# Expert phase: order of the transposes, unpacking copies, down projections and gate scaling across tiles on the tensor and vector engines

A Trainium2 kernel in raw Bass, reviewed for correctness before it was run.

## The reference

~~~python
import numpy as np
import jax
import jax.numpy as jnp
def _softmax(x, axis=-1):
    return jax.nn.softmax(x, axis=axis)
def _gelu(x):
    return jax.nn.gelu(x, approximate=True)
def _silu(x):
    return jax.nn.silu(x)
def _sigmoid(x):
    return jax.nn.sigmoid(x)
def _layernorm(x, axis=-1, eps=1e-05):
    m = jnp.mean(x, axis=axis, keepdims=True)
    v = jnp.var(x, axis=axis, keepdims=True)
    return (x - m) / jnp.sqrt(v + eps)
def _scatter_add(tgt, idx, src, axis=0):
    return tgt.at[idx].add(src)
def _segment_sum(src, seg, n):
    return jax.ops.segment_sum(src, seg, n)
kernel_name = 'mk_decoder_preln_d1_seqx_r4_4040d3'
def setup_inputs(seed: int=0):
    np.random.seed(seed)
    _w = jnp.asarray
    def _rec_inputs():
        import jax
        import jax.numpy as jnp
        _rk = jax.random.key(seed)
        x = -0.0002928 + 1 * jax.random.normal(jax.random.fold_in(_rk, 1), (16, 128, 256), jnp.float32)
        _lenS = 128 - jax.random.randint(jax.random.fold_in(_rk, 7), (16,), 0, max(1, 128 // 4) + 1, jnp.int32)
        _lenS2 = 128 - jax.random.randint(jax.random.fold_in(_rk, 8), (16,), 0, max(1, 128 // 4) + 1, jnp.int32)
        _ctx_1024P = jax.random.normal(jax.random.fold_in(_rk, 11), (16, 16, 256), jnp.float32)
        _ctx_1024c = jax.random.dirichlet(jax.random.fold_in(_rk, 511), 0.3 * jnp.ones((16,), jnp.float32), (16, 128))
        _ctx_1024t = jnp.einsum('bsk,bkd->bsd', _ctx_1024c, _ctx_1024P)
        _ctx_1024t = _ctx_1024t * jax.lax.rsqrt(jnp.mean(jnp.square(_ctx_1024t)) + 1e-12) * 0.953939
        ctx_1024 = -1.39393e-06 + 0.999914 * (_ctx_1024t + 0.3 * jax.random.normal(jax.random.fold_in(_rk, 611), (16, 128, 256), jnp.float32))
        return (x, ctx_1024)
    x, ctx_1024 = _rec_inputs()
    def _L0_attn_setup():
        import jax, jax.numpy as jnp
        import numpy as np
        def _rope_cos_sin(m, d, dtype=jnp.float32):
            i = jnp.arange(d // 2, dtype=dtype)
            theta = jnp.power(jnp.asarray(10000.0, dtype), -2.0 * (i - 1.0) / d)
            pos = jnp.arange(m, dtype=dtype)
            ang = pos[:, None] * theta[None, :]
            return (jnp.cos(ang), jnp.sin(ang))
        def _rotate(t, cos, sin):
            te = t[..., 0::2]
            to = t[..., 1::2]
            re = te * cos + to * sin
            ro = -te * sin + to * cos
            return jnp.stack((re, ro), axis=-1).reshape(t.shape)
        key = jax.random.key(seed)
        k1, k2, k3, k4 = jax.random.split(key, 4)
        b, m, d = (4, 512, 256)
        scale = 1.0 / np.sqrt(d)
        return {'x': jax.random.normal(k1, (b, m, d), dtype=jnp.float32), 'w_q': jax.random.normal(k2, (d, d), dtype=jnp.float32) * scale, 'w_k': jax.random.normal(k3, (d, d), dtype=jnp.float32) * scale, 'w_v': jax.random.normal(k4, (d, d), dtype=jnp.float32) * scale}
    _L0_attn_all = _L0_attn_setup()
    _L0_attn_in = {k: v for k, v in _L0_attn_all.items() if k in ('w_q', 'w_k', 'w_v')}
    del _L0_attn_all
    def _L0_xattn_setup():
        import jax, jax.numpy as jnp
        import numpy as np
        B, L, D_MODEL = (2, 512, 256)
        HEADS, DH, K = (8, 128, 64)
        DILATIONS = np.array([1, 1, 2, 2, 4, 4, 8, 8], dtype=np.int32)
        key = jax.random.key(seed)
        ks = jax.random.split(key, 8)
        s_in = 1.0 / np.sqrt(D_MODEL)
        s_c = 1.0 / np.sqrt(HEADS * DH)
        return {'query': jax.random.normal(ks[0], (B, L, D_MODEL), dtype=jnp.float32), 'key': jax.random.normal(ks[1], (B, L, D_MODEL), dtype=jnp.float32), 'value': jax.random.normal(ks[2], (B, L, D_MODEL), dtype=jnp.float32), 'Wq': jax.random.uniform(ks[3], (HEADS, DH, D_MODEL), minval=-s_in, maxval=s_in), 'bq': jnp.zeros((HEADS, DH), dtype=jnp.float32), 'Wk': jax.random.uniform(ks[4], (HEADS, DH, D_MODEL), minval=-s_in, maxval=s_in), 'bk': jnp.zeros((HEADS, DH), dtype=jnp.float32), 'Wv': jax.random.uniform(ks[5], (HEADS, DH, D_MODEL), minval=-s_in, maxval=s_in), 'bv': jnp.zeros((HEADS, DH), dtype=jnp.float32), 'Wc': jax.random.uniform(ks[6], (D_MODEL, HEADS * DH), minval=-s_c, maxval=s_c), 'bc': jnp.zeros((D_MODEL,), dtype=jnp.float32)}
    _L0_xattn_all = _L0_xattn_setup()
    _L0_xattn_in = {k: v for k, v in _L0_xattn_all.items() if k in ('Wq', 'bq', 'Wk', 'bk', 'Wv', 'bv', 'Wc', 'bc')}
    del _L0_xattn_all
    def _L0_ffn_setup():
        import jax, jax.numpy as jnp
        import numpy as np
        B, F, D, H, E, K = (4, 512, 256, 512, 8, 2)
        key = jax.random.key(seed)
        ks = jax.random.split(key, 9)
        sc = lambda k, shape, fan_in: jax.random.normal(k, shape, jnp.float32) * fan_in ** (-0.5)
        return {'x': jax.random.normal(ks[0], (B, F, D), jnp.float32), 'rw1': sc(ks[1], (D, D), D), 'rb1': jnp.zeros((D,), jnp.float32), 'rw2': sc(ks[2], (D, E), D), 'rb2': jnp.zeros((E,), jnp.float32), 'ew1': sc(ks[3], (E, D, H), D), 'eb1': jnp.zeros((E, H), jnp.float32), 'ew2': sc(ks[4], (E, H, D), H), 'eb2': jnp.zeros((E, D), jnp.float32)}
    _L0_ffn_all = _L0_ffn_setup()
    _L0_ffn_in = {k: v for k, v in _L0_ffn_all.items() if k in ('rw1', 'rb1', 'rw2', 'rb2', 'ew1', 'eb1', 'ew2', 'eb2')}
    del _L0_ffn_all
    return {'x': x, 'ctx_1024': ctx_1024, 'L0_attn_w_q': _L0_attn_in['w_q'], 'L0_attn_w_k': _L0_attn_in['w_k'], 'L0_attn_w_v': _L0_attn_in['w_v'], 'L0_xattn_Wq': _L0_xattn_in['Wq'], 'L0_xattn_bq': _L0_xattn_in['bq'], 'L0_xattn_Wk': _L0_xattn_in['Wk'], 'L0_xattn_bk': _L0_xattn_in['bk'], 'L0_xattn_Wv': _L0_xattn_in['Wv'], 'L0_xattn_bv': _L0_xattn_in['bv'], 'L0_xattn_Wc': _L0_xattn_in['Wc'], 'L0_xattn_bc': _L0_xattn_in['bc'], 'L0_ffn_rw1': _L0_ffn_in['rw1'], 'L0_ffn_rb1': _L0_ffn_in['rb1'], 'L0_ffn_rw2': _L0_ffn_in['rw2'], 'L0_ffn_rb2': _L0_ffn_in['rb2'], 'L0_ffn_ew1': _L0_ffn_in['ew1'], 'L0_ffn_eb1': _L0_ffn_in['eb1'], 'L0_ffn_ew2': _L0_ffn_in['ew2'], 'L0_ffn_eb2': _L0_ffn_in['eb2']}
def reference(x, ctx_1024, L0_attn_w_q, L0_attn_w_k, L0_attn_w_v, L0_xattn_Wq, L0_xattn_bq, L0_xattn_Wk, L0_xattn_bk, L0_xattn_Wv, L0_xattn_bv, L0_xattn_Wc, L0_xattn_bc, L0_ffn_rw1, L0_ffn_rb1, L0_ffn_rw2, L0_ffn_rb2, L0_ffn_ew1, L0_ffn_eb1, L0_ffn_ew2, L0_ffn_eb2):
    import jax
    import jax.numpy as jnp
    def _L0_attn_ref(x, w_q, w_k, w_v):
        import jax, jax.numpy as jnp
        import numpy as np
        def _rope_cos_sin(m, d, dtype=jnp.float32):
            i = jnp.arange(d // 2, dtype=dtype)
            theta = jnp.power(jnp.asarray(10000.0, dtype), -2.0 * (i - 1.0) / d)
            pos = jnp.arange(m, dtype=dtype)
            ang = pos[:, None] * theta[None, :]
            return (jnp.cos(ang), jnp.sin(ang))
        def _rotate(t, cos, sin):
            te = t[..., 0::2]
            to = t[..., 1::2]
            re = te * cos + to * sin
            ro = -te * sin + to * cos
            return jnp.stack((re, ro), axis=-1).reshape(t.shape)
        b, m, d = x.shape
        q = jnp.einsum('bmd,ed->bme', x, w_q)
        k = jnp.einsum('bmd,ed->bme', x, w_k)
        v = jnp.einsum('bmd,ed->bme', x, w_v)
        cos, sin = _rope_cos_sin(m, d, x.dtype)
        q_rot = _rotate(q, cos, sin)
        k_rot = _rotate(k, cos, sin)
        scores = jnp.einsum('bqd,bkd->bqk', q_rot, k_rot) / jnp.sqrt(jnp.asarray(d, x.dtype))
        causal = jnp.tril(jnp.ones((m, m), dtype=bool))
        scores = jnp.where(causal[None], scores, jnp.asarray(-jnp.inf, scores.dtype))
        attn = jax.nn.softmax(scores, axis=-1)
        return jnp.einsum('bqk,bkd->bqd', attn, v)
    def _L0_xattn_ref(query, key, value, Wq, bq, Wk, bk, Wv, bv, Wc, bc):
        import jax, jax.numpy as jnp
        import numpy as np
        B, L, D_MODEL = (2, 512, 256)
        HEADS, DH, K = (8, 128, 64)
        DILATIONS = np.array([1, 1, 2, 2, 4, 4, 8, 8], dtype=np.int32)
        Lq = query.shape[-2]
        q = jnp.einsum('bld,hed->bhle', query, Wq) + bq[:, None, :]
        k = jnp.einsum('bld,hed->bhle', key, Wk) + bk[:, None, :]
        v = jnp.einsum('bld,hed->bhle', value, Wv) + bv[:, None, :]
        offsets = jnp.arange(K) - (K - 1) // 2
        dil = jnp.asarray(DILATIONS)
        idx = jnp.arange(Lq)[None, :, None] + offsets[None, None, :] * dil[:, None, None]
        valid = (idx >= 0) & (idx < Lq)
        idxc = jnp.clip(idx, 0, Lq - 1)
        gather = jax.vmap(lambda xh, ih: xh[:, ih], in_axes=(1, 0), out_axes=1)
        k_win = gather(k, idxc)
        v_win = gather(v, idxc)
        scores = jnp.einsum('bhld,bhlkd->bhlk', q, k_win)
        scores = jnp.where(valid[None], scores, jnp.asarray(-1000000000.0, scores.dtype))
        attn = jax.nn.softmax(scores, axis=-1)
        out = jnp.einsum('bhlk,bhlkd->bhld', attn, v_win)
        out = out.transpose(0, 2, 1, 3).reshape(out.shape[0], Lq, HEADS * DH)
        return out @ Wc.T + bc
    def _L0_ffn_ref(x, rw1, rb1, rw2, rb2, ew1, eb1, ew2, eb2):
        import jax, jax.numpy as jnp
        import numpy as np
        B, F, D, H, E, K = (4, 512, 256, 512, 8, 2)
        b, f, d = x.shape
        t = x.reshape(b * f, d)
        logits = jax.nn.silu(t @ rw1 + rb1) @ rw2 + rb2
        vals, idx = jax.lax.top_k(logits, K)
        rows = jnp.arange(t.shape[0])[:, None]
        masked = jnp.full_like(logits, -jnp.inf).at[rows, idx].set(vals)
        w = jax.nn.softmax(masked, axis=1)
        eh = jax.nn.silu(jnp.einsum('td,edh->teh', t, ew1) + eb1[None])
        eo = jnp.einsum('teh,ehd->ted', eh, ew2) + eb2[None]
        y = t + jnp.einsum('te,ted->td', w, eo)
        return y.reshape(b, f, d)
    x = x + _L0_attn_ref(_layernorm(x, axis=-1), L0_attn_w_q, L0_attn_w_k, L0_attn_w_v)
    x = x + _L0_xattn_ref(_layernorm(x, axis=-1), ctx_1024, ctx_1024, L0_xattn_Wq, L0_xattn_bq, L0_xattn_Wk, L0_xattn_bk, L0_xattn_Wv, L0_xattn_bv, L0_xattn_Wc, L0_xattn_bc)
    x = x + _L0_ffn_ref(_layernorm(x, axis=-1), L0_ffn_rw1, L0_ffn_rb1, L0_ffn_rw2, L0_ffn_rb2, L0_ffn_ew1, L0_ffn_eb1, L0_ffn_ew2, L0_ffn_eb2)
    return x
_drawn_inputs = setup_inputs
def setup_inputs(seed=0):
    import zlib
    import numpy as np
    out = dict(_drawn_inputs(seed))
    spreads = {'L0_xattn_bq': (0.0, 0.1),
     'L0_xattn_bk': (0.0, 0.8),
     'L0_xattn_bv': (0.0, 0.1),
     'L0_xattn_bc': (0.0, 0.1),
     'L0_ffn_rb1': (0.0, 0.1),
     'L0_ffn_rb2': (0.0, 0.1),
     'L0_ffn_eb1': (0.0, 0.386),
     'L0_ffn_eb2': (0.0, 0.1)}
    factors = {}
    for name, (base, spread) in spreads.items():
        noise = np.random.default_rng([zlib.crc32(name.encode()), seed]).standard_normal(out[name].shape)
        drawn = base * np.exp(spread * noise) if base else spread * noise
        out[name] = jnp.asarray(drawn.astype(out[name].dtype))
    for name, factor in factors.items():
        out[name] = (out[name] * factor).astype(out[name].dtype)
    return out
~~~

## The kernel before

This version passed the check below.

Parts that the change does not touch are left out, as marked.

~~~python
from contextlib import ExitStack
import numpy as np
import concourse.bass as bass
from concourse import mybir
F32 = mybir.dt.float32
F16 = mybir.dt.float16
BF16 = mybir.dt.bfloat16
U32 = mybir.dt.uint32
ALU = mybir.AluOpType
ACT = mybir.ActivationFunctionType
AX = mybir.AxisListType.X
P = 128
B, L, D = 16, 128, 256
GB = 4
G = B // GB
TOK = GB * L
KC = D // P
H, DH = 8, 128
DILATIONS = (1, 1, 2, 2, 4, 4, 8, 8)
WIN = 64
E, HID = 8, 512
EPS = 1e-5
NEG = -1e30
UP = 256.0
DOWN = 1.0 / (UP * UP)
ATTN_SCALE = DOWN * DOWN / float(D) ** 0.5
ROW = 2 * D + 2 * E
def bc(ap, shape):
    return ap.to_broadcast(shape)
def attention_phase(nc, keep, dram, debug_out=None):
    (x, ctxt, w1a, w2a, wca, xbias, bcd, rw1, rb1, rw2, rb2, consts) = dram
    base, eidx, gate, rows = keep
    with ExitStack() as ctx:
        def sb(name, shape, dt=F32):
            return ctx.enter_context(nc.sbuf_tensor(name, shape, dt))
        def bank(name):
            return ctx.enter_context(nc.psum_tensor(name, [P, 512], F32))
        def sem(name):
            return ctx.enter_context(nc.semaphore(name))
# ... lines 40 to 99 left out
        TPA, TPB, PJ, SC, OV, OP = 8, 7, 14, (7, 6), 12, 5
# ... lines 101 to 154 left out
        def _(pool):
# ... lines 156 to 185 left out
            power(1, 0)
            front(0, after=False)
            with pool.Fori(0, G - 1) as g:
                back(g, True)
                front(g + 1)
            back(G - 1, False)
        @block.scalar
        def _(act):
# ... lines 194 to 212 left out
            def project(g, kind):
                for j in range(0, 8, 2):
# ... lines 215 to 222 left out
                    if kind == 1:
                        copy(v2[:, j // 2, 0:512], pj0[:], DOWN).then_inc(pj_free[0], 1)
                    else:
                        act.activation(out, pj0[:], ACT.Identity, bias=b, scale=DOWN).then_inc(pj_free[0], 1)
            def back(g, more):
# ... lines 228 to 267 left out
            copy(ch[:], cg[:], UP).then_inc(c_hi, 1)
            front(0, after=False)
            for i, (q, src) in enumerate(((wk_in, wkf), (wv_in, wvf), (wq_in, wqf))):
                act.wait_ge(q, 16)
# ... lines 272 to 276 left out
            with act.Fori(0, G - 1) as g:
                back(g, True)
                front(g + 1)
                router(g, g + 2)
            back(G - 1, False)
            router(G - 1, G)
        @block.vector
        def _(dve):
# ... lines 285 to 307 left out
            def early(g, part, after=True):
# ... lines 309 to 311 left out
                elif part == 1:
                    normed(1, g, xg)
                else:
                    if after:
                        dve.wait_ge(tpB_full, TPB * (g - 1) + 3)
# ... lines 317 to 339 left out
            def project(g, kind, between):
                for j in range(1, 8, 2):
# ... lines 342 to 346 left out
                    elif kind == 2:
                        dve.tensor_scalar(qT[:, j, :], pj1[:], DOWN, bias[:, j:j + 1],
                                          ALU.mult, ALU.add).then_inc(pj_free[1], 1)
                    else:
                        dve.tensor_scalar(v2[:, j // 2, 512:1024], pj1[:], DOWN, None,
                                          ALU.mult).then_inc(pj_free[1], 1)
# ... lines 353 to 481 left out
            dve.scalar_tensor_tensor(out=w1l[:], in0=w1f, scalar=UP, in1=w1h[:], op0=ALU.mult,
                                     op1=ALU.subtract).then_inc(w1_lo, 1)
            early(0, 2, after=False)
            front(0, after=False)
            dve.tensor_copy(identb[:], ident)
            dve.tensor_copy(masks[:], cst[:, 2 * P:7 * P].rearrange("p (m k) -> p m k", m=5)).then_inc(ready, 1)
# ... lines 488 to 495 left out
            with dve.Fori(0, G - 1) as g:
                back(g, True)
                front(g + 1)
                router(g)
            back(G - 1, False)
            router(G - 1)
        @block.tensor
        def _(pe):
# ... lines 504 to 543 left out
            def project(g, kind):
                for j in range(8):
                    pe.wait_ge(pj_free[j % 2], PJ * g + 2 + 4 * kind + j // 2)
                    if kind == 1:
                        b, n0 = j // 2, 1024 + 512 * (j % 2)
                        last = three(pj[j % 2][:],
                                     lambda c: cTh[:, c, b * P:(b + 1) * P], lambda c: cTl[:, c, b * P:(b + 1) * P],
                                     lambda c: w2h[:, c, n0:n0 + 512], lambda c: w2l[:, c, n0:n0 + 512])
                    else:
                        n0 = 1024 * kind + P * j
                        src = (cTh, cTl) if kind == 0 else (xTh, xTl)
                        last = three(pj[j % 2][:],
                                     lambda c: w2h[:, c, n0:n0 + P], lambda c: w2l[:, c, n0:n0 + P],
                                     lambda c: src[0][:, c, :], lambda c: src[1][:, c, :])
                    last.then_inc(pj_full[j % 2], 1)
            def back(g):
# ... lines 560 to 562 left out
                for b in range(GB):
                    s = slice(b * P, (b + 1) * P)
                    for c in range(KC):
                        last = pe.matmul(sc0[:, s], qr[:, c, s], kr[:, c, s], start=False,
                                         stop=(c == KC - 1), skip_group_check=True)
                last.then_inc(sc_full[0], 1)
# ... lines 569 to 592 left out
                for n in range(8 + 4):
                    if n < 8:
# ... lines 595 to 601 left out
                        for i in range(4):
                            last = pe.matmul(sc[s][:, i * P:(i + 1) * P], qT[:, h0 + i, t], kT[:, h0 + i, t],
                                             start=False, stop=True, skip_group_check=True)
                        last.then_inc(sc_full[s], 1)
                    if 2 <= n < 10:
# ... lines 607 to 655 left out
            pe.wait_ge(w1_lo, 1)
            front(0, after=False)
            pe.wait_ge(ready, 2)
            pe.wait_ge(w2_hi, 3)
# ... lines 660 to 670 left out
SLOTS = 3
TILES = (B * L * 2 + E * (P - 1)) // P
SKIP = 8192
MC = HID // P
RW = ROW // 2
def expert_phase(nc, keep, dram, out):
    (ew1, eb1, ew2, eb2, disp) = dram
    base, eidx, rows, picked = keep
    with ExitStack() as ctx:
        def sb(name, shape, dt=F32):
            return ctx.enter_context(nc.sbuf_tensor(name, shape, dt))
        def bank(name):
            return ctx.enter_context(nc.psum_tensor(name, [P, 512], F32))
        def sem(name):
            return ctx.enter_context(nc.semaphore(name))
# ... lines 686 to 690 left out
        ones2 = sb("ones2", [2, P], F16)
        dc = sb("dc", [P, P + P + TILES + B + E * E + B + E + P])
        c0 = 0
        cols = []
        for n in (P, P, TILES, B, E * E, B, E, P):
            cols.append(dc[:, c0:c0 + n])
            c0 += n
        before, iota_p, iota_t, steps, less, token, iota8, ident = cols
        hot = sb("hot", [P, 2, B, E])
        both = sb("both", [P, B, E], F16)
        beforeh, onesh, identh = sb("beforeh", [P, P], F16), sb("onesh", [P, P], F16), sb("identh2", [P, P], F16)
        over = sb("over", [P, E, B])
        ntiles, mixed, first, last_t, first_s = (sb("ntiles", [P, E]), sb("mixed", [P, E, E]), sb("first", [P, E]),
                                                 sb("last_t", [P, E]), sb("first_s", [P, E]))
        count = sb("count", [P, E])
        place, placed = sb("place", [P, B, E]), sb("placed", [P, 2, B, E])
        slot, sloti = sb("slot", [P, 2 * B]), sb("sloti", [P, 2 * B], mybir.dt.int32)
        ti, ri = sb("ti", [P, 2 * B], mybir.dt.int32), sb("ri", [P, 2 * B], mybir.dt.int32)
        tf, rf = sb("tf", [P, 2 * B]), sb("rf", [P, 2 * B])
        hot_r = sb("hot_r", [P, 2 * B, P], F16)
        hot_t, pay = sb("hot_t", [P, 2 * B, TILES]), sb("pay", [P, 2 * B, TILES], F16)
        signed = sb("signed", [P, 2, B])
        inv, mag, size, isneg, iszero, dsum = (sb(n, [P, TILES]) for n in ("inv", "mag", "size", "isneg", "iszero", "dsum"))
        src_row, dst_row = sb("src_row", [P, TILES], U32), sb("dst_row", [P, TILES], U32)
        below, texp = sb("below", [P, TILES, E]), sb("texp", [P, TILES])
        texp_i = sb("texp_i", [P, TILES], mybir.dt.int32)
        got = [sb(f"got{s}", [P, RW], U32) for s in range(SLOTS)]
        xt = [sb(f"xt{s}", [P, 4, P], F16) for s in range(SLOTS)]
        gate = [sb(f"gate{s}", [P, 1]) for s in range(SLOTS)]
        hT = [sb(f"hT{s}", [P, MC, P]) for s in range(SLOTS)]
        ys = [sb(f"ys{s}", [P, D]) for s in range(SLOTS)]
        z0 = sb("z0", [P, 2, GB, D])
        z1 = sb("z1", [P, 2, GB, D])
        fin = sb("fin", [P, 2, GB, D])
        rank = bank("rank")
        table = bank("table")
        tp = rank
        hb = [bank(f"h{s}") for s in range(SLOTS)]
        yb = [table, bank("y1"), bank("y2")]
        upl_in = [sem(f"up_in{i}") for i in range(4)]
        (down_in, small_in, disp_in, b2_lo_in) = (sem(n) for n in ("down_in", "small_in", "disp_in", "b2_lo_in"))
        up_hi, up_lo, b2_hi, b2_lo = (sem(n) for n in ("up_hi", "up_lo", "b2_hi", "b2_lo"))
        chain = sem("chain")
        rank_full, table_full, idx_done, texp_done = (sem(n) for n in ("rank_full", "table_full", "idx_done", "texp_done"))
        gathered = [sem(f"gathered{s}") for s in range(SLOTS)]
        scattered = [sem(f"scattered{s}") for s in range(SLOTS)]
        tp_full, tp_free = sem("tp_full"), sem("tp_free")
        h_full, silu_done = sem("h_full"), sem("silu_done")
        y_full, y_free = sem("y_full"), sem("y_free")
        z_in, out_done = [sem("z_in0"), sem("z_in1")], [sem("out_done0"), sem("out_done1")]
        summed, fin_done = sem("summed"), sem("fin_done")
        hot_pool = sem("hot_pool")
        rows_w = rows
        picked_t = picked.rearrange("(k g b p) d -> k g p b d", k=2, b=GB, p=P)
        out_t = out.rearrange("(g b) p d -> g p b d", b=GB)
        block = ctx.enter_context(nc.Block())
        @block.sync
        def _(sp):
            sp.dma_start(dc[:], disp).then_inc(disp_in, 16)
            for i in range(4):
                sp.dma_start(up_f[:, 2 * i:2 * i + 2, :], ew1[:, 2 * i:2 * i + 2, :]).then_inc(upl_in[i], 16)
            sp.dma_start(b1[:], eb1).then_inc(small_in, 16)
            sp.dma_start(b2f[:], eb2.rearrange("(a e) d -> a (e d)", a=1).broadcast_to([2, E * D])).then_inc(small_in, 16)
            sp.dma_start(down[:].rearrange("p e m d -> p (e m d)"), ew2).then_inc(down_in, 16)
            sp.wait_ge(b2_lo, 1)
            sp.dma_start(b2h[1:2, :], b2l[1:2, :]).then_inc(b2_lo_in, 16)
            for s in range(SLOTS):
                sp.wait_ge(scattered[s], 16 * (TILES // SLOTS))
            for g in range(G):
                if g >= 2:
                    sp.wait_ge(fin_done, g - 1)
                sp.dma_start(z0[:, g % 2], picked_t[0, g]).then_inc(z_in[g % 2], 16)
                sp.dma_start(z1[:, g % 2], picked_t[1, g]).then_inc(z_in[g % 2], 16)
                if g >= 1:
                    sp.wait_ge(fin_done, g)
                    sp.dma_start(out_t[g - 1], fin[:, (g - 1) % 2]).then_inc(out_done[(g - 1) % 2], 16)
            sp.wait_ge(fin_done, G)
            sp.dma_start(out_t[G - 1], fin[:, (G - 1) % 2]).then_inc(out_done[(G - 1) % 2], 16)
            for half in range(2):
                sp.wait_ge(out_done[half], 16 * (G // 2))
        @block.gpsimd
        def _(pool):
            def gather(t):
                s = t % SLOTS
                if t >= SLOTS:
                    pool.wait_ge(tp_free, t - SLOTS + 1)
                pool.indirect_dma_start(got[s][:], None, rows_w,
                                        bass.IndirectOffsetOnAxis(src_row[:, t:t + 1], 0),
                                        bounds_check=B * L - 1, oob_is_err=False).then_inc(gathered[s], 16)
            def scatter(t):
                s = t % SLOTS
                pool.wait_ge(y_free, t + 2)
                pool.indirect_dma_start(picked, bass.IndirectOffsetOnAxis(dst_row[:, t:t + 1], 0), ys[s][:], None,
                                        bounds_check=2 * B * L - 1, oob_is_err=False).then_inc(scattered[s], 16)
            pool.wait_ge(idx_done, 1)
            for t in range(TILES):
                gather(t)
                if t >= SLOTS:
                    scatter(t - SLOTS)
            for t in range(TILES - SLOTS, TILES):
                scatter(t)
        @block.scalar
        def _(act):
            for i in range(4):
                act.wait_ge(upl_in[i], 16)
                act.activation(up_h[:, 2 * i:2 * i + 2].rearrange("p e c n -> p e (c n)"), up_f[:, 2 * i:2 * i + 2, :],
                               ACT.Copy, scale=UP).then_inc(up_hi, 1)
            act.wait_ge(small_in, 32)
            act.activation(b2h[:], b2f[:], ACT.Copy, scale=UP).then_inc(b2_hi, 1)
            act.preload_act_table(ACT.Silu)
            act.wait_ge(texp_done, 1)
            with act.Fori(0, TILES // SLOTS) as i:
                for s in range(SLOTS):
                    e = act.value_load(texp_i[0:1, bass.ds(i * SLOTS + s, 1)], min_val=0, max_val=E - 1)
                    act.wait_ge(h_full, i * SLOTS + s + 1)
                    for m in range(MC):
                        last = act.activation(hT[s][:, m, :], hb[s][:, m * P:(m + 1) * P], ACT.Silu,
                                              bias=b1[:, bass.ds(e * MC + m, 1)], scale=DOWN)
                    last.then_inc(silu_done, 1)
        @block.vector
        def _(dve):
            step = [0]
            def done(ins):
                step[0] += 1
                ins.then_inc(chain, 1)
                dve.wait_ge(chain, step[0])
            dve.sem_inc(y_free, 1)
            dve.wait_ge(disp_in, 16)
            dve.tensor_copy(beforeh[:], before)
            dve.tensor_copy(identh[:], ident)
            dve.memset(onesh[:], 1.0)
            dve.memset(ones2[:], 1.0 / UP)
            for k in range(2):
                ins = dve.tensor_tensor(hot[:, k], iota8.unsqueeze(1).to_broadcast([P, B, E]),
                                        eidx[:, :, k:k + 1].to_broadcast([P, B, E]), ALU.is_equal)
            done(ins)
            done(dve.tensor_tensor(both[:], hot[:, 0], hot[:, 1], ALU.add))
            for k in range(2):
                ins = dve.tensor_scalar(signed[:, k, :], token, 1.0 - 2.0 * k, None, ALU.mult)
            done(ins)
            dve.wait_ge(rank_full, 1)
            done(dve.tensor_copy(count[:], rank[:, B * E:(B + 1) * E]))
            done(dve.tensor_tensor(over[:], count[:].unsqueeze(2).to_broadcast([P, E, B]),
                                   steps.unsqueeze(1).to_broadcast([P, E, B]), ALU.is_gt))
            done(dve.tensor_reduce(ntiles[:], over[:], AX, ALU.add))
            done(dve.tensor_tensor(mixed[:], ntiles[:].unsqueeze(1).to_broadcast([P, E, E]),
                                   less.rearrange("p (a b) -> p a b", a=E), ALU.mult))
            done(dve.tensor_reduce(first[:], mixed[:], AX, ALU.add))
            done(dve.tensor_scalar(first_s[:], first[:], float(P), None, ALU.mult))
            done(dve.tensor_tensor(place[:], rank[:, 0:B * E].rearrange("p (b e) -> p b e", b=B),
                                   first_s[:].unsqueeze(1).to_broadcast([P, B, E]), ALU.add))
            done(dve.tensor_tensor(placed[:].rearrange("p k b e -> p k (b e)"),
                                   hot[:].rearrange("p k b e -> p k (b e)"),
                                   place[:].rearrange("p b e -> p (b e)").unsqueeze(1).to_broadcast([P, 2, B * E]),
                                   ALU.mult))
            done(dve.tensor_reduce(slot[:], placed[:].rearrange("p k b e -> p (k b) e"), AX, ALU.add))
            done(dve.tensor_copy(sloti[:], slot[:]))
            dve.tensor_scalar(ti[:], sloti[:], 7, None, ALU.arith_shift_right)
            done(dve.tensor_scalar(ri[:], sloti[:], P - 1, None, ALU.bitwise_and))
            dve.tensor_copy(tf[:], ti[:])
            done(dve.tensor_copy(rf[:], ri[:]))
            for q in range(2 * B):
                ins = dve.tensor_scalar(hot_r[:, q, :], iota_p, rf[:, q:q + 1], None, ALU.is_equal)
            dve.tensor_tensor(hot_t[:], iota_t.unsqueeze(1).to_broadcast([P, 2 * B, TILES]),
                              tf[:].unsqueeze(2).to_broadcast([P, 2 * B, TILES]), ALU.is_equal).then_inc(chain, 1)
            step[0] += 1
            dve.wait_ge(chain, step[0])
            done(dve.tensor_tensor(pay[:], hot_t[:], signed[:].rearrange("p k b -> p (k b)").unsqueeze(2)
                                   .to_broadcast([P, 2 * B, TILES]), ALU.mult))
            global TABLE_STEP
            TABLE_STEP = step[0]
            done(dve.tensor_tensor(last_t[:], first[:], ntiles[:], ALU.add))
            done(dve.tensor_tensor(below[:], last_t[:].unsqueeze(1).to_broadcast([P, TILES, E]),
                                   iota_t.unsqueeze(2).to_broadcast([P, TILES, E]), ALU.is_le))
            done(dve.tensor_reduce(texp[:], below[:], AX, ALU.add))
            done(dve.tensor_scalar(texp[:], texp[:], float(E - 1), None, ALU.min))
            dve.tensor_copy(texp_i[:], texp[:]).then_inc(texp_done, 1)
            dve.wait_ge(table_full, 1)
            done(dve.tensor_copy(inv[:], table[:, 0:TILES]))
            done(dve.scalar_tensor_tensor(out=mag[:], in0=inv[:], scalar=-1.0, in1=inv[:], op0=ALU.mult, op1=ALU.max))
            dve.tensor_scalar(size[:], mag[:], -1.0, None, ALU.add)
            dve.tensor_scalar(isneg[:], inv[:], 0.0, float(B * L), ALU.is_lt, ALU.mult)
            done(dve.tensor_scalar(iszero[:], inv[:], 0.0, float(SKIP), ALU.is_equal, ALU.mult))
            dve.tensor_scalar(src_row[:], size[:], 0.0, None, ALU.max)
            done(dve.tensor_tensor(dsum[:], size[:], isneg[:], ALU.add))
            dve.tensor_tensor(dst_row[:], dsum[:], iszero[:], ALU.add).then_inc(idx_done, 1)
            for i in range(4):
                dve.wait_ge(up_hi, i + 1)
                dve.scalar_tensor_tensor(out=up_l[:, 2 * i:2 * i + 2].rearrange("p e c n -> p e (c n)"),
                                         in0=up_f[:, 2 * i:2 * i + 2, :], scalar=UP,
                                         in1=up_h[:, 2 * i:2 * i + 2].rearrange("p e c n -> p e (c n)"),
                                         op0=ALU.mult, op1=ALU.subtract).then_inc(up_lo, 1)
            dve.wait_ge(b2_hi, 1)
            dve.scalar_tensor_tensor(out=b2l[:], in0=b2f[:], scalar=UP, in1=b2h[:], op0=ALU.mult,
                                     op1=ALU.subtract).then_inc(b2_lo, 1)
            def take(t, s):
                e = dve.value_load(texp_i[0:1, bass.ds(t, 1)], min_val=0, max_val=E - 1)
                dve.wait_ge(tp_full, t + 1)
                dve.tensor_copy(xt[s][:].rearrange("p a b -> p (a b)"), tp[:].bitcast(F16)[:, 0:4 * P])
                dve.tensor_copy(gate[s][:], got[s][:].bitcast(F32)[:, bass.ds(e + D, 1)]).then_inc(tp_free, 1)
            def weigh(t, s, n, after=True):
                if after:
                    dve.wait_ge(scattered[s], 16 * n)
                dve.wait_ge(y_full, t + 1)
                dve.tensor_scalar(ys[s][:], yb[s][:, 0:D], gate[s][:], None, ALU.mult).then_inc(y_free, 1)
            take(0, 0)
            take(1, 1)
            for s in range(SLOTS):
                weigh(s, s, 0, after=False)
                take(s + 2, (s + 2) % SLOTS)
            with dve.Fori(1, TILES // SLOTS - 1) as i:
                for s in range(SLOTS):
                    t = i * SLOTS + s
                    weigh(t, s, i)
                    take(t + 2, (s + 2) % SLOTS)
            t = TILES - SLOTS
            weigh(t, 0, TILES // SLOTS - 1)
            take(t + 2, 2)
            weigh(t + 1, 1, TILES // SLOTS - 1)
            weigh(t + 2, 2, TILES // SLOTS - 1)
            for g in range(G):
                dve.wait_ge(z_in[g % 2], 32 * (g // 2 + 1))
                dve.tensor_tensor(z0[:, g % 2], z0[:, g % 2], z1[:, g % 2], ALU.add).then_inc(summed, 1)
                dve.wait_ge(summed, g + 1)
                if g >= 2:
                    dve.wait_ge(out_done[g % 2], 16 * (g // 2))
                dve.tensor_tensor(fin[:, g % 2], z0[:, g % 2], base[:, g * GB:(g + 1) * GB, :], ALU.add)\
                    .then_inc(fin_done, 1)
        @block.tensor
        def _(pe):
            pe.wait_ge(chain, 2)
            flat = both[:].rearrange("p b e -> p (b e)")
            pe.matmul(rank[:, 0:B * E], beforeh[:], flat, start=True, stop=True, skip_group_check=True)
            for b in range(B):
                n = B - b
                ins = pe.matmul(rank[:, (b + 1) * E:(B + 1) * E].rearrange("p (n e) -> p n e", n=n), onesh[:],
                                both[:, b:b + 1, :].to_broadcast([P, n, E]), start=False, stop=True,
                                skip_group_check=True)
            ins.then_inc(rank_full, 1)
            pe.wait_ge(chain, TABLE_STEP)
            for q in range(2 * B):
                ins = pe.matmul(table[:, 0:TILES], hot_r[:, q, :], pay[:, q, :], start=(q == 0), stop=(q == 2 * B - 1))
            ins.then_inc(table_full, 1)
            def turn(t, s, n):
                pe.wait_ge(gathered[s], 16 * n)
                pe.wait_ge(tp_free, t)
                g = got[s][:].bitcast(F16)
                v = tp[:].bitcast(F16)
                for j in range(4):
                    ins = pe.transpose(v[:, j * P:(j + 1) * P], g[:, j * P:(j + 1) * P], identh[:])
                ins.then_inc(tp_full, 1)
            def hidden(t, s):
                e = pe.value_load(texp_i[0:1, bass.ds(t, 1)], min_val=0, max_val=E - 1)
                pe.wait_ge(tp_free, t + 1)
                for m in range(MC):
                    k = 0
                    for c in range(KC):
                        for w, x in ((up_h, c), (up_h, KC + c), (up_l, c)):
                            lhs = w[:, bass.ds(e, 1), c, m * P:(m + 1) * P].rearrange("p a n -> p (a n)")
                            ins = pe.matmul(hb[s][:, m * P:(m + 1) * P], lhs, xt[s][:, x, :],
                                            start=(k == 0), stop=(k == 3 * KC - 1))
                            k += 1
                ins.then_inc(h_full, 1)
                return e
            def outer(t, s, e, first):
                pe.wait_ge(silu_done, t + 1)
                if not first:
                    pe.wait_ge(y_free, t - SLOTS + 2)
                for m in range(MC):
                    pe.matmul(yb[s][:, 0:D], hT[s][:, m, :],
                              down[:, bass.ds(e, 1), m, :].rearrange("p a n -> p (a n)"), start=(m == 0), stop=False)
                ins = pe.matmul(yb[s][:, 0:D], ones2[:], b2h[:, bass.ds(e * D, D)], start=False, stop=True)
                ins.then_inc(y_full, 1)
            turn(0, 0, 1)
            pe.wait_ge(up_hi, 4)
            pe.wait_ge(up_lo, 4)
            pe.wait_ge(down_in, 16)
            pe.wait_ge(b2_lo_in, 16)
            e0 = hidden(0, 0)
            turn(1, 1, 1)
            e1 = hidden(1, 1)
            outer(0, 0, e0, True)
            turn(2, 2, 1)
            e2 = hidden(2, 2)
            outer(1, 1, e1, True)
            turn(3, 0, 2)
            with pe.Fori(1, TILES // SLOTS - 1) as i:
                t = i * SLOTS
                ep = pe.value_load(texp_i[0:1, bass.ds(t - 1, 1)], min_val=0, max_val=E - 1)
                for s in range(SLOTS):
                    e = hidden(t + s, s)
                    outer(t + s - 1, (s + 2) % SLOTS, ep, False)
                    turn(t + s + 1, (s + 1) % SLOTS, i + 1 if s < 2 else i + 2)
                    ep = e
            t = TILES - SLOTS
            n = TILES // SLOTS
            ep = pe.value_load(texp_i[0:1, t - 1:t], min_val=0, max_val=E - 1)
            for s in range(SLOTS):
                e = hidden(t + s, s)
                outer(t + s - 1, (s + 2) % SLOTS, ep, False)
                if s < 2:
                    turn(t + s + 1, s + 1, n)
                ep = e
            outer(t + 2, 2, ep, False)
def extra_data(np, n, data):
    f = np.float32
    p = np.arange(P)
    row = lambda v: np.tile(np.asarray(v, f), (P, 1))
    data["ew1"] = n["L0_ffn_ew1"].reshape(E, KC, P, HID).transpose(2, 0, 1, 3).reshape(P, E, KC * HID)
    data["eb1"] = n["L0_ffn_eb1"].reshape(E, MC, P).transpose(2, 0, 1).reshape(P, E * MC)
    data["ew2"] = n["L0_ffn_ew2"].reshape(E, MC, P, D).transpose(2, 0, 1, 3).reshape(P, E * MC * D)
    data["eb2"] = n["L0_ffn_eb2"]
    data["disp"] = np.concatenate([
        (p[:, None] < p[None, :]).astype(f), row(p), row(np.arange(TILES)), row(P * np.arange(B)),
        row((np.arange(E)[None, :] < np.arange(E)[:, None]).reshape(-1)),
        (np.arange(B)[None, :] * P + p[:, None] + 1).astype(f), row(np.arange(E)), np.eye(P, dtype=f)], axis=1)
def build(nc, a, out):
    rows = nc.dram_tensor("rows", [B * L, ROW // 2], U32, kind="Internal").ap()
    picked = nc.dram_tensor("picked", [2 * B * L, D], F32, kind="Internal").ap()
    with ExitStack() as ctx:
        base = ctx.enter_context(nc.sbuf_tensor("base", [P, B, D], F32))
        eidx = ctx.enter_context(nc.sbuf_tensor("eidx", [P, B, 2], F32))
        attention_phase(nc, (base, eidx, None, rows),
                        tuple(a[k] for k in ("x", "ctx", "w1", "w2", "wc", "xbias", "bc", "rw1", "rb1", "rw2", "rb2",
                                             "consts")))
        expert_phase(nc, (base, eidx, rows, picked), tuple(a[k] for k in ("ew1", "eb1", "ew2", "eb2", "disp")), out)
def shape_constants(np):
    f = np.float32
    i = np.arange(D // 2, dtype=f)
    theta = np.power(f(10000.0), (f(-2.0) * (i - f(1.0)) / f(D)).astype(f)).astype(f)
    ang = (np.arange(L, dtype=f)[:, None] * theta[None, :]).astype(f)
    q = np.arange(L)[:, None]
    k = np.arange(L)[None, :]
    masks = [np.where(k <= q, 0.0, NEG)]
    for d in (1, 2, 4, 8):
        off = k - q
        ok = (off % d == 0) & (off // d >= -((WIN - 1) // 2)) & (off // d <= WIN - 1 - (WIN - 1) // 2)
        masks.append(np.where(ok, 0.0, NEG))
    return np.concatenate([np.cos(ang).T, np.sin(ang).T] + masks + [np.eye(P), np.tile(np.arange(E), (P, 1))],
                          axis=1).astype(f)
def kernel(**inputs):
    import numpy as np
    import concourse.bacc as bacc
    from concourse.bass_utils import run_bass_kernel_spmd
    def chunks(a):
        return a.reshape(KC, P, -1).transpose(1, 0, 2)
    n = {k: np.asarray(v) for k, v in inputs.items()}
    wq, wk, wv = n["L0_attn_w_q"], n["L0_attn_w_k"], n["L0_attn_w_v"]
    data = {
        "x": n["x"],
        "ctx": n["ctx_1024"],
        "w1": chunks(np.concatenate([wq[0::2], wq[1::2], wk[0::2], wk[1::2], wv], axis=0).T),
        "w2": chunks(np.concatenate([n["L0_xattn_" + w].reshape(H * DH, D) for w in ("Wk", "Wv", "Wq")], axis=0).T),
        "wc": n["L0_xattn_Wc"].T.reshape(H, DH, D).transpose(1, 0, 2),
        "xbias": np.concatenate([n["L0_xattn_" + w].T for w in ("bq", "bk", "bv")], axis=1),
        "bc": n["L0_xattn_bc"],
        "rw1": chunks(n["L0_ffn_rw1"]),
        "rb1": n["L0_ffn_rb1"].reshape(KC, P).T,
        "rw2": chunks(n["L0_ffn_rw2"]),
        "rb2": n["L0_ffn_rb2"],
        "consts": shape_constants(np),
    }
    extra_data(np, n, data)
    nc = bacc.Bacc("TRN2", target_bir_lowering=False, num_devices=1)
    arrays, aps = {}, {}
    for name, a in data.items():
        arrays["in_" + name] = np.ascontiguousarray(a)
        aps[name] = nc.dram_tensor("in_" + name, a.shape, mybir.dt.from_np(a.dtype), kind="ExternalInput").ap()
    out = nc.dram_tensor("out", [B, L, D], F32, kind="ExternalOutput").ap()
    build(nc, aps, out)
    r = run_bass_kernel_spmd(nc, [arrays], core_ids=[0])
    return r.results[0]["out"]
~~~

## The change

The expert phase runs 39 token tiles through three slots. The change issues the work that prepares the next tile before the work that finishes an older one. The tensor engine transposes tile t+2 before the down projection of tile t, and the vector engine unpacks tile t+2 before it scales the result of tile t by its gate. The next hidden layer should then find its operand ready sooner, with the same buffers and semaphore counts.

~~~diff
--- before.py
+++ after.py
@@ -895,20 +895,19 @@
                 dve.tensor_scalar(ys[s][:], yb[s][:, 0:D], gate[s][:], None, ALU.mult).then_inc(y_free, 1)
             take(0, 0)
             take(1, 1)
             for s in range(SLOTS):
+                take(s + 2, (s + 2) % SLOTS)
                 weigh(s, s, 0, after=False)
-                take(s + 2, (s + 2) % SLOTS)
             with dve.Fori(1, TILES // SLOTS - 1) as i:
                 for s in range(SLOTS):
                     t = i * SLOTS + s
+                    take(t + 2, (s + 2) % SLOTS)
                     weigh(t, s, i)
-                    take(t + 2, (s + 2) % SLOTS)
             t = TILES - SLOTS
-            weigh(t, 0, TILES // SLOTS - 1)
             take(t + 2, 2)
-            weigh(t + 1, 1, TILES // SLOTS - 1)
-            weigh(t + 2, 2, TILES // SLOTS - 1)
+            for s in range(SLOTS):
+                weigh(t + s, s, TILES // SLOTS - 1)
             for g in range(G):
                 dve.wait_ge(z_in[g % 2], 32 * (g // 2 + 1))
                 dve.tensor_tensor(z0[:, g % 2], z0[:, g % 2], z1[:, g % 2], ALU.add).then_inc(summed, 1)
                 dve.wait_ge(summed, g + 1)
@@ -968,29 +967,29 @@
             pe.wait_ge(b2_lo_in, 16)
             e0 = hidden(0, 0)
             turn(1, 1, 1)
             e1 = hidden(1, 1)
+            turn(2, 2, 1)
             outer(0, 0, e0, True)
-            turn(2, 2, 1)
             e2 = hidden(2, 2)
+            turn(3, 0, 2)
             outer(1, 1, e1, True)
-            turn(3, 0, 2)
             with pe.Fori(1, TILES // SLOTS - 1) as i:
                 t = i * SLOTS
                 ep = pe.value_load(texp_i[0:1, bass.ds(t - 1, 1)], min_val=0, max_val=E - 1)
                 for s in range(SLOTS):
                     e = hidden(t + s, s)
+                    turn(t + s + 1, (s + 1) % SLOTS, i + 1 if s < 2 else i + 2)
                     outer(t + s - 1, (s + 2) % SLOTS, ep, False)
-                    turn(t + s + 1, (s + 1) % SLOTS, i + 1 if s < 2 else i + 2)
                     ep = e
             t = TILES - SLOTS
             n = TILES // SLOTS
             ep = pe.value_load(texp_i[0:1, t - 1:t], min_val=0, max_val=E - 1)
             for s in range(SLOTS):
                 e = hidden(t + s, s)
-                outer(t + s - 1, (s + 2) % SLOTS, ep, False)
                 if s < 2:
                     turn(t + s + 1, s + 1, n)
+                outer(t + s - 1, (s + 2) % SLOTS, ep, False)
                 ep = e
             outer(t + 2, 2, ep, False)
 def extra_data(np, n, data):
     f = np.float32
~~~

## The check

The check is the build for the chip, then a run in the instruction-level simulator with its race detector on. The run must end, and the outputs must be finite and agree with the reference within bounds. The ways it can end:

A. it passes
B. a data race: two accesses to the same memory (SBUF, PSUM or DRAM) that nothing orders, a PSUM bank conflict among them
C. a semaphore race: a wait that different increments can meet, or an increment or clear that is not ordered with a wait and can change what the wait sees
D. deadlock or hang: instructions wait on each other for ever, whether the build finds the cycle, the simulator stops, or the run times out
E. NaN or inf turns up in an output or on the way
F. wrong values: finite, but they differ from the reference by more than the check allows
G. a read of memory that was never written or still holds another tile's data, or an access out of bounds
H. the build refuses the kernel: no space, an operand or instruction that the hardware rules do not allow, or a check of the builder such as low-precision accumulation
I. the chip stops the program with an error

## The review, before the run

`TILES` is 5112 // 128 = 39, so there are 13 rounds of three slots. The new orders are:
- PE: `hidden(t+1)`, `turn(t+2)`, `outer(t)`, `hidden(t+2)`.
- DVE: `take(t+2)`, `weigh(t)`, `take(t+3)`, `weigh(t+1)`.

**Deadlock.** This is the main risk, because `take(t+2)` now stands in front of `weigh(t)`.
- `take(t+2)` needs `turn(t+2)`, which needs gather t+2. Pool issues that gather after scatter t-2, whose wait `y_free >= t` means `weigh(t-2)`. On DVE `weigh(t-2)` and `weigh(t-1)` both precede `take(t+2)`.
- `turn(t+2)` also waits `tp_free >= t+2`, which is `take(t+1)`, already required by `hidden(t+1)`.
- `outer(t)` waits `y_free >= t-1`, which is the initial increment plus weighs 0 to t-3. It no longer stands in front of `turn(t+2)`.
- Start: gathers 0 to 3 need at most `tp_free` 1. Takes 0, 1 and 2 run, then `outer(0)`, `weigh(0)` (`y_free` = 2) and scatter 0. Gather 4 follows; `turn(4)` needs it, and gather 3 already feeds `turn(3)`. Gather 5 needs `weigh(1)`, which precedes `take(5)`.
- Tail: `take(38)` needs gather 38, which follows scatter 34 and so `weigh(34)`. That weigh ran in the last loop trip. No cycle is found.

**Counts.**
- DVE takes: 0–1, then 2–4, then 5–37 in the loop (i = 1..11), then 38. Weighs: 0–2, 3–35, 36–38. That is 39 each.
- The tail weighs wait `scattered[s] >= 192`, which is 12 scatters of the slot. This is right for tiles 36 to 38.
- PE turns: 0–3 before the loop, 4–36 in it, 37 and 38 after. The `gathered` counts still match: tile 36 is the thirteenth in slot 0, which is `i + 2` at i = 11.

**Buffers.**
- `tp`: each `turn` waits `tp_free >= t`, so the previous `take` has finished reading the bank. No other user of `rank` remains. Transposes fall between closed accumulation groups.
- `got`: gather t+3 waits `tp_free >= t+1`, raised by the gate copy, the last reader.
- `xt`: `take(t+3)` waits for `turn(t+3)`, which PE issues after `hidden(t)`.
- `hb`: `outer(t)` waits `silu_done >= t+1` and still precedes `hidden(t+3)`.
- `hT`: the silu of t+3 waits for `hidden(t+3)`, which follows `outer(t)`.
- `yb`: `outer(t+3)` waits `y_free >= t+2`, exactly `weigh(t)`. `outer(2)` needs 1, supplied by `dve.sem_inc(y_free, 1)`.
- `ys`: `weigh(t)` still waits for the scatter of t-3.

**Least trusted: `gate`.** It has three slots, and `take(t+3)` overwrites what `weigh(t)` reads.
- Takes now run one further ahead, but `weigh(t)` still precedes `take(t+3)` on DVE; the two are now neighbours. Only the copy into `xt` lies between the read and the write.
- This is a read followed by a write on one in-order engine. The old version had no semaphore path from `weigh(t)` to `take(t+3)` either: the gather of t+3 reaches only `weigh(t-1)`, and `outer(t+1)` only `weigh(t-2)`. The detector accepted that.
- The Trainium skill's page "VectorE: DVE Perf Modes" warns of an unguarded same-engine read after write. That direction, `take(t)` to `weigh(t)`, is closed. The gate copy raises `tp_free`, `hidden(t)` waits on it, and `outer(t)` then raises `y_full`, on which `weigh(t)` waits.

**Semaphore races.** `tp_free`, `y_free`, `tp_full` and `y_full` each have one incrementing engine. The DMA counters have one slot's transfer in flight per waited value.

**Registers and numerics.** `ep` and `e` pass to the same `outer` calls, and `turn` loads no register. Arithmetic, shapes, dtypes and index ranges are unchanged.

A 0.92, B 0.03, C 0.01, D 0.02, E 0.003, F 0.01, G 0.003, H 0.003, I 0.001.

Forecast: A

## The result

The version failed with a data race.

~~~text
RaceCondition: Single-core race (core 0)
WRITE(gate0) without proper synchronization with prior op READ(gate0) which is DVE instruction #674, but this WRITE is only synchronized with DVE instructions through #673.
Prior Instruction I-3166 : DVE TensorScalarPtr wait:S[y_full]>=1 out=[dt.float32@ys0_set:[[256, 128], [1, 256]]] in=[dt.float32@table_set:[[512, 128], [1, 256]], dt.float32@gate0_set:[[1, 128], [1, 1]]] op0=AluOpType.mult reverse0=False op1=AluOpType.bypass reverse1=False apply_transpose=False is_tensor_scalar_addr=False is_scalar_tensor_tensor=False is_tensor_tensor_scan=False negate_second_output=False  update:S[y_free]++1
Current Instruction I-3178 : DVE TensorCopy out=[dt.float32@gate0_set:[[1, 128], [1, 1]]] in=[dt.float32@got0_set:R[DVE_tmp_3183][[264, 128], [1, 1]]]  update:S[tp_free]++1
~~~

## The repair

A later version passed the same check. Against the failing version:

~~~diff
--- before.py
+++ after.py
@@ -877,32 +877,34 @@
             for i in range(4):
                 dve.wait_ge(up_hi, i + 1)
                 dve.scalar_tensor_tensor(out=up_l[:, 2 * i:2 * i + 2].rearrange("p e c n -> p e (c n)"),
                                          in0=up_f[:, 2 * i:2 * i + 2, :], scalar=UP,
                                          in1=up_h[:, 2 * i:2 * i + 2].rearrange("p e c n -> p e (c n)"),
                                          op0=ALU.mult, op1=ALU.subtract).then_inc(up_lo, 1)
             dve.wait_ge(b2_hi, 1)
             dve.scalar_tensor_tensor(out=b2l[:], in0=b2f[:], scalar=UP, in1=b2h[:], op0=ALU.mult,
                                      op1=ALU.subtract).then_inc(b2_lo, 1)
-            def take(t, s):
+            def take(t, s, after=True):
                 e = dve.value_load(texp_i[0:1, bass.ds(t, 1)], min_val=0, max_val=E - 1)
                 dve.wait_ge(tp_full, t + 1)
                 dve.tensor_copy(xt[s][:].rearrange("p a b -> p (a b)"), tp[:].bitcast(F16)[:, 0:4 * P])
+                if after:
+                    dve.wait_ge(y_free, t - SLOTS + 2)
                 dve.tensor_copy(gate[s][:], got[s][:].bitcast(F32)[:, bass.ds(e + D, 1)]).then_inc(tp_free, 1)
             def weigh(t, s, n, after=True):
                 if after:
                     dve.wait_ge(scattered[s], 16 * n)
                 dve.wait_ge(y_full, t + 1)
                 dve.tensor_scalar(ys[s][:], yb[s][:, 0:D], gate[s][:], None, ALU.mult).then_inc(y_free, 1)
-            take(0, 0)
-            take(1, 1)
+            take(0, 0, after=False)
+            take(1, 1, after=False)
             for s in range(SLOTS):
-                take(s + 2, (s + 2) % SLOTS)
+                take(s + 2, (s + 2) % SLOTS, after=s > 0)
                 weigh(s, s, 0, after=False)
             with dve.Fori(1, TILES // SLOTS - 1) as i:
                 for s in range(SLOTS):
                     t = i * SLOTS + s
                     take(t + 2, (s + 2) % SLOTS)
                     weigh(t, s, i)
             t = TILES - SLOTS
             take(t + 2, 2)
             for s in range(SLOTS):
~~~

## Which parts matter

Each of these was run through the same check:

- only the part of the repair at lines 886 to 886 (from `def take(t, s):`) of the failing version: failed with a data race, as before
- the repair without its part at lines 890 to 890 (from `dve.tensor_copy(gate[s][:], got[s][:].bitcast(F32)[:, bass.ds(e + D, 1`) of the failing version: failed with a data race, as before
- the repair without its part at lines 896 to 899 (from `take(0, 0)`) of the failing version: was refused by the build ("ValueError: I-4754: sem-ge-imm wait on semaphore #217 (y_free) compares with -1, which the hardware reads as unsigned 4294967295. A wait value must be between 0 and 2147483647. /   line 1062, in kernel: r = run_bass_kernel_spmd(nc, [arrays], core_ids=[0])")

## Why

The fault is a write after read on `gate`. `weigh(t, …)` reads `gate[s][:]` as its scalar operand, and `take(t + 3, …)` overwrites the same slot with `dve.tensor_copy(gate[s][:], …)`. After the change no wait orders the two.

The message names the first such pair. The prior instruction waits `S[y_full]>=1`, writes `ys0` and reads `gate0`, so it is `weigh(0, 0, 0, after=False)`. The current one copies from `got0` to `gate0`. The next `take` on slot 0 is `take(3, 0)`, issued at s = 1 of the Python loop in front of the `Fori`.

The new DVE order there is `take(2, 2)`, `weigh(0)`, `take(3, 0)`. The waits behind `take(3, 0)` reach back as follows.
- `take(3, 0)` waits `tp_full >= 4`, which `turn(3, 0, 2)` raises.
- `turn(3, 0, 2)` waits `tp_free >= 3`. The gate copy at the end of `take(2, 2)` raises that.
- It also waits for gather 3. Pool issues that gather in front of scatter 0, and it waits only `tp_free >= 1`.
- `outer(0, 0, e0, True)`, which precedes it on PE, skips the `y_free` wait.

So the latest DVE instruction known to be finished is the gate copy of `take(2, 2)`. In code order the next DVE operation is `weigh(0)`. This agrees with "only synchronized with DVE instructions through #673" for a read that is #674.

In the earlier order, `weigh(t)`, `take(t+2)`, `weigh(t+1)`, `take(t+3)`, the same chain ended at the gate copy of `take(t+2)`. That copy came after `weigh(t)` on DVE, so the read was covered by way of `tp_free`. The swap moved `weigh(t)` behind the instruction that had covered it, and nothing else took over.

The repair adds `dve.wait_ge(y_free, t - SLOTS + 2)` in front of the gate copy. `y_free` is 1 from `dve.sem_inc(y_free, 1)` plus one for each `weigh`. A value of t − 1 therefore means that weighs 0 to t − 3 are done, and `weigh(t-3)` is the last reader of that slot. For t = 3 the wait is for 2, which is `weigh(0)`. This is a real completion order, so it cures the race. The copy into `xt` stays ahead of the wait.

The runs of parts decide between the lines. The new signature alone still races, and the repair without the inserted wait still races, so the wait is the cure. Without the changed calls the build refuses a wait of −1, which is `take(0, 0)`: 0 − 3 + 2. Those calls keep the wait from reaching a negative value and do not order the race. By the arithmetic `take(1, 1)` would wait for 0 and `take(2, 2)` for 1, which the initial increment already meets; whether those two need the exemption was not run.

The repair leaves the reordered PE calls as they are. By reading, the DVE swap alone breaks the chain, since the old PE order gave `turn(t+3)` nothing later than `weigh(t-2)` by way of `outer(t+1)`. Neither swap was run alone. Whether the reordering, with the extra wait, saves time is not shown.

## On a chip

Nothing shown settles whether a chip would be harmed. The page "VectorE: DVE Perf Modes" measures stale same-engine reads after a write and reports that one intervening DVE op removes them; it gives no measurement for a write after a read. Here the code puts the copy into `xt` between the read of `gate` and its overwrite, so harm looks unlikely, but that is inference.

## The review in hindsight

The review named `gate` as the place of least trust and then cleared it, with B at 0.03. The step that went wrong reads: "The old version had no semaphore path from `weigh(t)` to `take(t+3)` either: the gather of t+3 reaches only `weigh(t-1)`, and `outer(t+1)` only `weigh(t-2)`. The detector accepted that."

Two edges into `take(t+3)` were followed and the third was not. `turn` holds `pe.wait_ge(tp_free, t)`, so `turn(t+3)` waits for the gate copy of `take(t+2)`. In the old order that copy came after `weigh(t)`, so the path existed. The review quoted this very wait under `tp`, but never used it for `gate`.

From the false premise it inferred that the detector lets program order on DVE stand for a write after read. The passing version gave no evidence of that for `gate`, because there the pair was ordered by semaphores. Walking `tp_full`, `tp_free` and the gate copy back in both orders would have shown the cover reaching past `weigh(t)` in the old order and ending just before it in the new one.

The counts and the deadlock analysis agree with the code, and the repaired version, which keeps these orders and counts, passed.

## What to carry to other kernels

When two operations on one engine are swapped, list the pairs that the old order covered through a later instruction's semaphore, and follow every wait of the second access back again. On its own engine an increment covers nothing behind the instruction that carries it, so a reader moved behind that increment loses that cover even if every count stays the same.

Do not infer that the race detector accepts program order from a version that passed; first rule out an indirect semaphore path. When adding a wait computed from a tile number, work out its value for the first tiles, since the build refuses a negative one.
